# A change to a kernel

A Trainium2 kernel in Tile. Each change is traced through the code before it is run; then its result is given, and at the end why.

## The inputs

From the reference program:

~~~python
kernel_name = 'mk_adj_resnorm_d4_adj_128_860c49'
~~~

The reference program's inputs, by name, type and shape:

~~~text
x: float32 [2708, 128]
adj: float32 [2708, 2708]
L1_gnn_msg_w: float32 [128, 256]
L1_gnn_msg_b: float32 [128]
L1_gnn_upd_w: float32 [128, 256]
L1_gnn_upd_b: float32 [128]
L1_gnn_ln_w: float32 [128]
L1_gnn_ln_b: float32 [128]
L2_gnn_W: float32 [128, 128]
L2_gnn_b: float32 [128]
L2_gnn_gamma: float32 [128]
L2_gnn_beta: float32 [128]
L3_gnn_w1: float32 [4, 128, 128]
L3_gnn_w2: float32 [4, 128, 128]
L3_gnn_a: float32 [4, 128]
L3_gnn_Wlin: float32 [4, 128, 128]
L3_gnn_w: float32 [512, 128]
~~~

## The kernel

This version passes the check below. Parts that the changes do not touch are left out, as marked.

~~~python
from contextlib import ExitStack
import concourse.bass as bass
import concourse.tile as tile
from concourse import mybir
from concourse.bass import ds
from concourse.masks import make_identity
from concourse._compat import with_exitstack
FP = mybir.dt.float32
AF = mybir.ActivationFunctionType
ALU = mybir.AluOpType
AX = mybir.AxisListType
PSUM = bass.MemoryType.PSUM
P = 128
# ... lines 14 to 22 left out
I32 = mybir.dt.int32
# ... lines 24 to 26 left out
HD = HEADS * D
# ... lines 28 to 35 left out
BLOCKS3 = [
# ... lines 37 to 40 left out
KINDS = sorted({g for g, _ in BLOCKS3})
BASE3 = [4 * sum(g * j for g, j in BLOCKS3[:b]) for b in range(len(BLOCKS3))]
CHUNK3 = [4 * sum(j for _, j in BLOCKS3[:b]) for b in range(len(BLOCKS3) + 1)]
NB3 = len(BLOCKS3)
# ... lines 45 to 59 left out
def gnn_resnorm_kernel(
    ctx: ExitStack,
# ... lines 62 to 80 left out
):
# ... lines 82 to 94 left out
    def column(pool, src, name):
        t = pool.tile([P, 1], FP, name=name)
        nc.scalar.dma_start(t, src.unsqueeze(1))
# ... lines 98 to 102 left out
    def over_blocks(row):
        return row.unsqueeze(1).to_broadcast((P, NBLK, D))
    def layernorm(pool, h, dst):
# ... lines 106 to 108 left out
        nc.vector.tensor_reduce(red, h, AX.X, ALU.add)
        nc.vector.tensor_scalar(red, red, 1.0 / D, None, ALU.mult)
        nc.vector.tensor_tensor(
            h, h, red.unsqueeze(2).to_broadcast((P, NBLK, D)), ALU.subtract
        )
        nc.scalar.activation(sq, h, AF.Square)
        nc.vector.tensor_reduce(rstd, sq, AX.X, ALU.add)
# ... lines 116 to 118 left out
        nc.vector.tensor_tensor(
            dst, h, rstd.unsqueeze(2).to_broadcast((P, NBLK, D)), ALU.mult
# ... lines 121 to 162 left out
    keep = ctx.enter_context(tc.tile_pool(name="keep", bufs=1))
# ... lines 164 to 170 left out
    RW = HD + D + HEADS
    t2_dram = tables.tile([NBLK * P, RW], FP, name="t2_dram")
    ls = keep.tile([P, NBLK, LW], FP, name="ls")
    idx = keep.tile([P, NBLK, SLOTS], I32, name="idx")
    perm = keep.tile([P, NBLK], I32, name="perm")
    flag = keep.tile([P, 1], I32, name="flag")
# ... lines 177 to 180 left out
    idx3 = keep.tile([P, CHUNK3[NB3]], I32, name="idx3")
    val3 = keep.tile([P, CHUNK3[NB3]], FP, name="val3")
    rank = keep.tile([P, NBLK], I32, name="rank")
    node3 = keep.tile([P, NB3, 2], FP, name="node3")
    nc.gpsimd.memset(node3, 0.0)
    to3 = keep.tile([P, NB3], I32, name="to3")
    in32 = keep.tile([P, 1], FP, name="in32")
# ... lines 188 to 207 left out
    def rsqrt(small, n, count, v):
# ... lines 209 to 211 left out
        yi, ti = y.bitcast(I32), t.bitcast(I32)
        nc.vector.tensor_scalar(ti, v.bitcast(I32), 1, None, ALU.arith_shift_right)
        yield
        nc.vector.tensor_scalar(yi, ti, -1.0, float(0x5F3759DF), ALU.mult, ALU.add)
# ... lines 216 to 236 left out
    def deviation(small, n, count, h, sums, newton=True):
# ... lines 238 to 240 left out
        for j in range(count):
            nc.scalar.activation(
                junk[0:n], h[:, j, :], AF.Square, bias=sums[:, j : j + 1],
                accum_out=var[0:n, j : j + 1],
# ... lines 245 to 254 left out
    def normalised(small, n, count, h, sums, dst, newton=True):
# ... lines 256 to 264 left out
    graph = ExitStack()
# ... lines 266 to 268 left out
    with ExitStack() as layer:
        ring = layer.enter_context(tc.tile_pool(name="ring", bufs=RING))
        work = layer.enter_context(tc.tile_pool(name="work", bufs=1))
        small = layer.enter_context(tc.tile_pool(name="small", bufs=2))
        engine = mybir.EngineType
        hand = ExitStack()
        part = ExitStack()
        sums_ps = part.enter_context(tc.tile_pool(name="sums_ps", bufs=7, space=PSUM))
        hand.enter_context(tc.manual_schedule(engines={engine.DVE}))
# ... lines 278 to 288 left out
        places_i = work.tile([P, CAND], I32, name="places_i")
        nc.gpsimd.iota(places_i, pattern=[[-256, CAND]], base=256 * CAND, channel_multiplier=0)
        places = work.tile([P, CAND], FP, name="places")
        nc.vector.tensor_copy(places, places_i)
        node_i = work.tile([P, NBLK], I32, name="node_i")
        nc.gpsimd.iota(node_i, pattern=[[P, NBLK]], base=0, channel_multiplier=1)
# ... lines 295 to 298 left out
        for b in range(NBLK):
            nc.gpsimd.memset(caps[:, b : b + 1], float(CAPS[b]))
# ... lines 301 to 319 left out
        def clear_diagonal(part, n):
            nc.gpsimd.affine_select(
                out=part, in_=part, compare_op=ALU.not_equal, fill=0.0, base=0,
                pattern=[[-1, n]], channel_multiplier=1,
            )
        def count_and_sum(b, rows):
# ... lines 326 to 340 left out
            nc.scalar.activation(
                junk[0:n, :], rows[0:n, :], AF.Sign, accum_out=cnt[0:n, b : b + 1]
            )
        def extract(b, rows):
# ... lines 345 to 366 left out
            nc.vector.tensor_scalar(
                junk[0:n], cv[0:n], LOW, None, ALU.is_ge, ALU.add,
                accum_out=wrong[0:n, b, 1:2],
# ... lines 370 to 373 left out
            nc.vector.tensor_reduce(
                high[0:n, b : b + 1], cv[0:n].rearrange("p (s e) -> p s e", e=8)[:, :, 0],
                AX.X, ALU.max,
# ... lines 377 to 395 left out
        def ranking(g):
# ... lines 397 to 400 left out
            nc.vector.tensor_scalar(
                nkey, node[:, b0:b1], -1.0, float(b0 * P + rows - 1), ALU.mult, ALU.add
# ... lines 403 to 416 left out
            for b in range(nb):
                junk = work.tile([P, N], I8, name="junk")
                nc.scalar.activation(
                    junk[:, 0:rows], key_all, AF.Sign, bias=nkey[:, b : b + 1],
                    accum_out=above[g][:, b : b + 1],
# ... lines 422 to 428 left out
        def lists(b0, b1):
# ... lines 430 to 432 left out
            code = small.tile(shape, I32, name=f"code{nb}", tag="code", bufs=1)
            seg = small.tile(shape, I32, name=f"seg{nb}", tag="seg", bufs=1)
            low = small.tile(shape, I32, name=f"low{nb}", tag="low", bufs=1)
# ... lines 436 to 443 left out
            nc.vector.tensor_scalar(seg, seg, -1.0, float(CAND), ALU.mult, ALU.add)
            nc.vector.tensor_scalar(seg, seg, 3, None, ALU.arith_shift_right)
            nc.vector.tensor_scalar(seg, seg, float(NSEG - 1), 0.0, ALU.min, ALU.max)
            cols = rows[:, :, SLOTS + 1 : 2 * SLOTS]
            nc.vector.scalar_tensor_tensor(cols, seg, float(SEGW), low, ALU.mult, ALU.add)
            nc.vector.tensor_scalar(cols, cols, float(N - 1), 0.0, ALU.min, ALU.max)
            nc.vector.scalar_tensor_tensor(cols, v1, 0.0, cols, ALU.is_gt, ALU.mult)
            nc.vector.tensor_scalar(
                seg, seg, float(SPAN), float(127 - TOP), ALU.mult, ALU.add
# ... lines 453 to 486 left out
        def load3(b):
            k, j = BLOCKS3[b]
# ... lines 489 to 502 left out
        def spread(b, po, c0):
            g, j = BLOCKS3[b]
            c, q = P // g, 4 * j
            e = g * c
            for i, k0 in enumerate((0, SLOTS)):
                part = mine.tile([P, g, c], FP, name=f"spread{g}", tag="spread", bufs=2)
                nc.vector.tensor_tensor(
                    part,
                    lists3[:, b % 6, k0 : k0 + c].unsqueeze(1).to_broadcast((P, g, c)),
                    of_row[g].unsqueeze(2).to_broadcast((P, g, c)),
# ... lines 513 to 525 left out
            nc.vector.tensor_scalar(bad[0:n], node3[0:n, b, 0:1], float(c - 1), None, ALU.is_gt)
            nc.vector.scalar_tensor_tensor(
                bad[0:n], node3[0:n, b, 0:1], 1.0, bad[0:n], ALU.is_lt, ALU.add
            )
        kinds = small.tile([P, 32], I32, name="kinds", bufs=1)
        nc.gpsimd.iota(kinds, pattern=[[1, 32]], base=0, channel_multiplier=0)
        row_i = small.tile([P, 1], I32, name="row_i", bufs=1)
        nc.gpsimd.iota(row_i, pattern=[[1, 1]], base=0, channel_multiplier=1)
        four_i = small.tile([P, 4], I32, name="four_i", bufs=1)
        nc.gpsimd.iota(four_i, pattern=[[-32, 4]], base=0, channel_multiplier=1)
        four = small.tile([P, 4], FP, name="four", bufs=1)
        more4 = small.tile([P, 4], FP, name="more4", bufs=1)
        nc.vector.tensor_scalar(more4, four_i, 0.0, None, ALU.is_ge)
        nc.vector.scalar_tensor_tensor(four, four_i, 32.0, more4, ALU.is_lt, ALU.mult)
        nc.vector.tensor_scalar(row_i, row_i, 31, None, ALU.bitwise_and)
        nc.vector.tensor_copy(in32, row_i)
        of_row, of_chunk = {}, {}
        for g in KINDS:
            j = 32 // g
            u = small.tile([P, j, g], FP, name=f"u{g}", tag="u")
            nc.vector.tensor_scalar(
                u.rearrange("p j g -> p (j g)"), kinds[:, 0 : j * g], in32, None, ALU.is_equal
            )
            of_row[g] = keep.tile([P, g], FP, name=f"of_row{g}")
            nc.vector.tensor_reduce(of_row[g], u.rearrange("p j g -> p g j"), AX.X, ALU.add)
            w = small.tile([P, j], FP, name=f"w{g}", tag="w")
            nc.vector.tensor_reduce(w, u, AX.X, ALU.add)
            of_chunk[g] = keep.tile([P, j, 4], FP, name=f"of_chunk{g}")
            nc.vector.tensor_tensor(
                of_chunk[g], w.unsqueeze(2).to_broadcast((P, j, 4)),
                four.unsqueeze(1).to_broadcast((P, j, 4)), ALU.mult,
# ... lines 557 to 587 left out
        for b in range(SPLIT):
# ... lines 589 to 596 left out
            if b == SPLIT - 2:
                nc.vector.tensor_scalar(wrong[:, :, 4], diag, 0.0, None, ALU.is_lt)
# ... lines 599 to 611 left out
        nc.vector.tensor_scalar(zero, deg, 0.0, None, ALU.is_equal)
# ... lines 613 to 617 left out
        def layer0(b0, count, n):
# ... lines 619 to 621 left out
            for j in range(count):
# ... lines 623 to 626 left out
                nc.vector.scalar_tensor_tensor(
                    h[0:n, j, 0:f1], accs0[k][0:n, c0 : c0 + f1], deg[0:n, jb : jb + 1],
                    xs[0:n, jb, 0:f1], ALU.mult, ALU.add,
                    **({} if two else {"accum_out": sums[0:n, j : j + 1]}),
                )
                if two:
# ... lines 633 to 636 left out
                    nc.vector.tensor_reduce(sums[0:n, j : j + 1], h[0:n, j, :], AX.X, ALU.add)
            sums, v = sums[0:n, 0:count], var[0:n, 0:count]
            nc.vector.tensor_scalar(sums, sums, -1.0 / D, None, ALU.mult)
            for j in range(count):
                junk = small.tile([P, D], BF, name="ln_junk")
                nc.scalar.activation(
                    junk[0:n], h[0:n, j, :], AF.Square, bias=sums[:, j : j + 1],
                    accum_out=v[:, j : j + 1],
# ... lines 645 to 692 left out
        part.close()
        hand.close()
# ... lines 695 to 706 left out
        def messages(b, x_s, three):
# ... lines 708 to 730 left out
            for c0, c1 in chunks_of(kk):
# ... lines 732 to 739 left out
                nc.vector.tensor_tensor(
                    mk, mk, s_ps[0:n].unsqueeze(1).to_broadcast((n, kc, D)), ALU.add
# ... lines 742 to 748 left out
        def update(b, x_s, x_st, parts):
# ... lines 750 to 769 left out
            nc.vector.scalar_tensor_tensor(
                h, h, 1.0, x_s[0:n, 1, :], ALU.mult, ALU.add, accum_out=s0
# ... lines 772 to 774 left out
            nc.vector.scalar_tensor_tensor(
                h, h, rstd[0:n, 0:1], x_b[0:n], ALU.mult, ALU.add, accum_out=s1
# ... lines 777 to 785 left out
        def transposed(b, rows, cleared=False):
            r0, n = BLOCKS[b]
            junk = work.tile([P, N], I8, name="junk")
            nc.scalar.activation(
                junk[0:n, :], rows[0:n, :], AF.Relu, scale=-1.0,
                accum_out=wrong[0:n, b, 0:1],
# ... lines 792 to 821 left out
                        )
        accs2 = []
        b_row = row_on_all(keep, l2_b, "b_row")
        gamma_row = row_on_all(keep, gamma, "gamma_row")
        beta_row = row_on_all(keep, beta, "beta_row")
        def layer2(k):
            b, n = TURNS[k], BLOCKS[TURNS[k]][1]
            at = ring.tile([P, N], FP, name="at_rows", tag="rows")
            gather(at[0:n, :], at_dram, perm[0:n, b : b + 1])
            for ib in range(NBLK) if k == 0 else ORDER:
                i0, m = BLOCKS[ib]
                nc.tensor.matmul(
                    accs2[ib // 4][0:m, (ib % 4) * D : (ib % 4 + 1) * D],
                    lhsT=at[0:n, i0 : i0 + m],
                    rhs=xw[0:n, b, :],
                    start=(k == 0 and ib % 4 == 0),
                    stop=(k == NBLK - 1 and ib in (3, 7, 11, 15, 19, 20)),
                )
        def searched_again(b):
            rows, (r0, n) = load(b), BLOCKS[b]
            clear_diagonal(rows[0:n, r0 : r0 + n], n)
            return rows
        rows_of[NFULL] = searched_again(NFULL)
        again = list(range(SPLIT))
        ahead = own_row(0)
        left = list(range(SPLIT, NBLK))
        for i, b in enumerate(TURNS):
            if i == SPLIT - 2:
                sorted_lists(1)
            x_s, ahead = ahead, own_row(TURNS[i + 1]) if i + 1 < NBLK else None
            three = beside3(i)
            if i == 2 or i == SPLIT + 1:
                for b3 in beside3(i + 1):
                    load3(b3)
            for b3 in beside3(i + 2) if three or beside3(i + 1) else []:
                load3(b3)
            x_st, agg = messages(b, x_s, three)
            for _ in range(2 if i < 1 else 1):
                if left:
                    e = left.pop(0)
                    transposed(e, rows_of[e], True)
                    run(extract(e, rows_of[e]))
                    if e == SPLIT:
                        ranked(1)
                    if e == NBLK - 3:
                        run(place(SPLIT, NBLK - 2, lists(SPLIT, NBLK - 2)))
                    if e == NBLK - 1:
                        run(place(NBLK - 2, NBLK, lists(NBLK - 2, NBLK)))
            update(b, x_s, x_st, agg)
            for _ in range(2 if i in (9, 10, 11) else 1):
                if i and again:
                    e = again.pop(0)
                    transposed(e, load(e))
            if i == 11:
                accs2.extend(banks("acc2_"))
            if i >= 11:
                for k in range(2 * (i - 11), min(i, 2 * (i - 10))):
                    layer2(k)
        layer2(NBLK - 1)
        nc.vector.tensor_tensor(wrong[:, :, 1], wrong[:, :, 1], cnt, ALU.subtract)
        nc.vector.tensor_scalar(wrong[0:NREM, :, 2], high[0:NREM, :], HIGH, None, ALU.is_ge)
        nc.vector.tensor_scalar(
            wrong[:, 0:NFULL, 2], high[:, 0:NFULL], HIGH, None, ALU.is_ge
        )
        odd = work.tile([P, NBLK * 5], FP, name="odd")
        odd_sum = work.tile([P, 1], FP, name="odd_sum")
        nc.vector.tensor_scalar(
            odd, wrong.rearrange("p b k -> p (b k)"), 0.0, None, ALU.not_equal, ALU.add,
            accum_out=odd_sum,
        )
        odd3 = work.tile([P, 1], FP, name="odd3")
        nc.vector.tensor_reduce(odd3, wrong3, AX.X, ALU.add)
        nc.vector.tensor_tensor(odd_sum, odd_sum, odd3, ALU.add)
# ... lines 895 to 900 stand in the diff
        hb = work.tile([P, NBLK, D], FP, name="hb")
        x2 = work.tile([P, NBLK, D], FP, name="x2")
        nc.sync.dma_start(x2[:, 0:NFULL, :], natural(x2_dram, 0, NFULL))
        nc.sync.dma_start(x2[0:NREM, NFULL, :], x2_dram[NFULL * P : N, :])
        a_all = keep.tile([P, HEADS, D], FP, name="a_all")
        nc.scalar.dma_start(a_all, att.partition_broadcast(P))
        w1_sb = keep.tile([P, HEADS, D], FP, name="w1_s")
        nc.scalar.dma_start(w1_sb, w1.rearrange("h k o -> k h o"))
        w2_sb = work.tile([P, HEADS, D], FP, name="w2_s")
        nc.scalar.dma_start(w2_sb, w2.rearrange("h k o -> k h o"))
        w_a1 = keep.tile([P, HEADS], FP, name="w_a1")
        w_a2 = work.tile([P, HEADS], FP, name="w_a2")
        def broad(row, n, count):
            return row[0:n].unsqueeze(1).to_broadcast((n, count, D))
        ps_m = own_ps.tile([P, 512], FP, name="ps_m", tag="own")
        ps_v = tail_ps.tile([P, 512], FP, name="ps_v", tag="tail")
        for b0, count, n in quads():
            a = accs2[b0 // 4].rearrange("p (j d) -> p j d", d=D)[0:n, b0 % 4 : b0 % 4 + count]
            nc.vector.tensor_tensor(hb[0:n, b0 : b0 + count], a, broad(b_row, n, count), ALU.add)
            for b in range(b0, b0 + count):
                nc.tensor.matmul(
                    ps_m[:, 0:D], lhsT=ones[0:n, :], rhs=hb[0:n, b, :],
                    start=(b == 0), stop=(b == NBLK - 1),
                )
        for w, wa in ((w2_sb, w_a2), (w1_sb, w_a1)):
            prod = small.tile([P, HEADS, D], FP, name="w_prod")
            nc.vector.tensor_tensor(prod, w, a_all, ALU.mult)
            nc.vector.tensor_reduce(wa, prod, AX.X, ALU.add)
            nc.vector.tensor_scalar(wa, wa, 0.01, None, ALU.mult)
        mean = work.tile([P, D], FP, name="bn_mean")
        scale = work.tile([P, D], FP, name="bn_scale")
        nc.vector.tensor_scalar(mean, ps_m[:, 0:D], 1.0 / N, None, ALU.mult)
        for b0, count, n in quads():
            h = hb[0:n, b0 : b0 + count]
            sq = small.tile([P, 4, D], FP, name="bn_sq")
            nc.vector.tensor_tensor(h, h, broad(mean, n, count), ALU.subtract)
            nc.scalar.activation(sq[0:n, 0:count], h, AF.Square)
            for j in range(count):
                nc.tensor.matmul(
                    ps_v[:, 0:D], lhsT=ones[0:n, :], rhs=sq[0:n, j, :],
                    start=(b0 + j == 0), stop=(b0 + j == NBLK - 1),
                )
        sent = []
        nc.vector.tensor_scalar(scale, ps_v[:, 0:D], 1.0 / N, EPS, ALU.mult, ALU.add)
# ... lines 945 to 950 stand in the diff
            nc.vector.tensor_tensor(h, h, broad(beta_row, n, count), ALU.add)
            nc.vector.scalar_tensor_tensor(h, h, 0.2, h, ALU.mult, ALU.max)
            sums = small.tile([P, 4], FP, name="sums2")
            for j in range(count):
                nc.vector.scalar_tensor_tensor(
                    hb[0:n, b0 + j, :], hb[0:n, b0 + j, :], 1.0, x2[0:n, b0 + j, :],
                    ALU.mult, ALU.add, accum_out=sums[0:n, j : j + 1],
                )
            normalised(
                small, n, count, h, sums[0:n, 0:count], xs[0:n, b0 : b0 + count, :],
                newton=False,
            )
            w = (count - 1) * P + n
            nc.sync.dma_start(
                t2_dram[b0 * P : b0 * P + w, HD : HD + D].rearrange("(b p) w -> p b w", p=n),
                xs[0:n, b0 : b0 + count, :],
            )
            for b in range(b0, b0 + count):
                did = scatter(x3_dram, rank[0:n, b : b + 1], xs[0:n, b, :])
                for before in sent:
                    tc.declare_no_dep(
                        did, before, query=mybir.DependencyQuery.ANY_SYNC,
                        reason="each row has a place of its own",
                    )
                sent.append(did)
            pt = bank.tile([P, 512], FP, name="pt_x3", tag="bank")
            for j in range(count):
                nc.tensor.transpose(
                    pt[:, j * P : j * P + n], xs[0:n, b0 + j, :], ident[0:n, 0:n]
                )
            xt = small.tile([P, 512], FP, name="xt3")
            nc.scalar.copy(xt[:, 0:w], pt[:, 0:w])
            for j in range(count):
                at = slice(j * P, j * P + n)
                pm = bank.tile([P, 512], FP, name="pm_t", tag="bank")
                nc.tensor.matmul(pm[0:n], lhsT=xt[:, at], rhs=w2_sb, start=True, stop=True)
                pa = bank.tile([P, 512], FP, name="pa_t", tag="bank")
                nc.tensor.matmul(
                    pa[0:n, 0:HEADS], lhsT=xt[:, at], rhs=w_a2, start=True, stop=True
                )
                row = small.tile([P, HD], FP, name="t_row", bufs=4)
                nc.scalar.copy(row[0:n], pm[0:n])
                beta_t = small.tile([P, HEADS], FP, name="beta_t", bufs=4)
                nc.vector.tensor_copy(beta_t[0:n], pa[0:n, 0:HEADS])
# ... lines 995 to 1000 stand in the diff
        mine = layer.enter_context(tc.tile_pool(name="s3_mine", bufs=2))
        got = layer.enter_context(tc.tile_pool(name="s3_got", bufs=GOT))
        small = layer.enter_context(tc.tile_pool(name="s3_small", bufs=3))
        ps_z = layer.enter_context(tc.tile_pool(name="s3_ps_z", bufs=1, space=PSUM))
        ps_a = layer.enter_context(tc.tile_pool(name="s3_ps_a", bufs=1, space=PSUM))
        ps_o = layer.enter_context(tc.tile_pool(name="s3_ps_o", bufs=1, space=PSUM))
        ps_t = layer.enter_context(tc.tile_pool(name="s3_ps_t", bufs=1, space=PSUM))
        ps_m = layer.enter_context(tc.tile_pool(name="s3_ps_m", bufs=1, space=PSUM))
        layer.enter_context(
            tc.manual_schedule(engines={engine.PE, engine.DVE, engine.Activation})
        )
        wout_sb = work.tile([P, HEADS, D], FP, name="wout_s")
        nc.scalar.dma_start(wout_sb, wout.rearrange("(h k) o -> k h o", h=HEADS))
        wlin_t = []
        for hd in range(HEADS):
            raw = small.tile([P, P], FP, name="raw_wl")
            nc.scalar.dma_start(raw, wlin[hd])
            pt = ps_t.tile([P, 512], FP, name="pt_wl", tag="pt")
            nc.tensor.transpose(pt[:, 0:P], raw, ident)
            t = work.tile([P, P], FP, name=f"wlin_s{hd}")
            nc.vector.tensor_copy(t, pt[:, 0:P])
            wlin_t.append(t)
        a_99 = work.tile([P, HEADS, D], FP, name="a_99")
        nc.vector.tensor_scalar(a_99, a_all, 0.99, None, ALU.mult)
        a_ps = ps_a.tile([P, HD], FP, name="a_ps")
        nc.vector.tensor_copy(a_ps, a_99.rearrange("p h d -> p (h d)"))
        y = work.tile([P, NB3, D], FP, name="y_s")
        sums3 = work.tile([P, NB3], FP, name="sums3")
# ... lines 1029 to 1070 stand in the diff
            if w not in picks:
                picks[w] = work.tile([P, 4 * w], FP, name=f"pick{w}")
                nc.scalar.copy(
                    picks[w].rearrange("p (r w) -> p r w", r=4),
                    ident.rearrange("p (r w) -> p r w", r=4)[:, :, 0:w],
                )
            return picks[w]
        own_x = work.tile([P, 6, D], FP, name="own_x")
        nc.gpsimd.memset(own_x, 0.0)
        def own_rows(b):
            k, j = BLOCKS3[b]
            x_o = own_x[:, b % 6, :]
            for r in range(4):
                r0 = BASE3[b] + r * j * k
                nc.sync.dma_start(x_o[32 * r : 32 * r + j * k, :], x3_dram[r0 : r0 + j * k, :])
            return x_o
        own, closing, finishing, preparing, wide, sums_of = {}, [], [], [], [], {}
        few = ps_m.tile([P, 512], FP, name="few_ps")
        pds = [few[:, 32 * i : 32 * i + 32].rearrange("p (k h) -> p k h", h=HEADS) for i in (0, 1)]
        turn_ps, own_ps3, term_ps, out_ps = (
            few[:, 128:256], few[:, 64 : 64 + HEADS], few[:, 256:384], few[:, 384:512]
        )
        def wide_bank(name):
            while wide:
                yield
            wide.append(ps_t.tile([P, 512], FP, name=name, tag="pt"))
        def own_terms(b):
            g, jj = BLOCKS3[b]
            e, q = g * (P // g), 4 * jj
            x_o = own[b][0]
            nc.tensor.transpose(turn_ps, x_o, ident)
            yield
            x_ot = mine.tile([P, P], FP, name="x_ot")
            nc.scalar.copy(x_ot, turn_ps)
            yield
            yield from wide_bank("x1_ps")
            p1 = wide[0]
            nc.tensor.matmul(p1, lhsT=x_ot, rhs=w1_sb, start=True, stop=True)
            nc.tensor.matmul(own_ps3, lhsT=x_ot, rhs=w_a1, start=True, stop=True)
            yield
            x1 = mine.tile([P, HD], FP, name="x1")
            nc.scalar.copy(x1, p1)
            wide.clear()
            al = mine.tile([P, 32, HEADS], FP, name="al")
            nc.vector.tensor_tensor(
                al[:, 0:q, :],
                own_ps3.unsqueeze(1).to_broadcast((P, q, HEADS)),
                of_chunk[g].rearrange("p j r -> p (j r)")[:, 0:q].unsqueeze(2).to_broadcast(
                    (P, q, HEADS)
                ),
                ALU.mult,
            )
            yield
            nc.tensor.matmul(
                term_ps[0:e, 0 : q * HEADS], lhsT=alike[g],
                rhs=al[:, 0:q, :].rearrange("p q h -> p (q h)"), start=True, stop=True,
            )
            yield
            al_e = mine.tile([P, 32, HEADS], FP, name="al_e", bufs=4)
            nc.scalar.copy(
                al_e[0:e, 0:q, :].rearrange("p q h -> p (q h)"), term_ps[0:e, 0 : q * HEADS]
            )
            own[b] = (x_o, x1, al_e)
        def repeated(b, j, g4):
            g, _ = BLOCKS3[b]
            e = g * (P // g)
            z3 = ps_z.tile([P, 3, HD], FP, name="z3")
            z1 = ps_z.tile([P, HD], FP, name="z1")
            for r in range(4):
                rows = slice(32 * r, 32 * r + 32)
                nc.tensor.matmul(
                    z3[0:e, r, :] if r < 3 else z1[0:e],
                    lhsT=copies[g][rows, j, :], rhs=own[b][1][rows, :],
                    start=True, stop=r < 3, skip_group_check=r == 3,
                )
            nc.tensor.matmul(
                z1[0:e], lhsT=ident[0:e, 0:e], rhs=g4[0:e, 3, 0:HD],
                start=False, stop=True, skip_group_check=True,
            )
            return z3, z1
        def scores(e, r, z, a, g4, sc):
            for hd in range(HEADS):
                part_of = slice(hd * D, (hd + 1) * D)
                nc.vector.scalar_tensor_tensor(
# ... lines 1155 to 1167 stand in the diff
                        junk[0:e], g4[0:e, r, hd * D : (hd + 1) * D], AF.Identity,
                        accum_out=sc[0:e, r, hd : hd + 1],
                    )
        def rest(b, js, g4s, sc):
            g, jj = BLOCKS3[b]
            x_o, _, al = own[b]
            e, k = g * (P // g), 4 * len(js)
            s = sc[0:e, 0:k, :]
            nc.vector.tensor_tensor(s, s, al[0:e, 4 * js[0] : 4 * js[0] + k, :], ALU.add)
            for i in range(len(js)):
                s4 = sc[0:e, 4 * i : 4 * i + 4, :]
                nc.vector.tensor_tensor(s4, s4, g4s[i][0:e, :, HD + D : RW], ALU.add)
            yield
            nc.scalar.activation(s, s, AF.Tanh, scale=0.125)
            nc.scalar.activation(s, s, AF.Exp, scale=8.0)
            yield
            c0 = CHUNK3[b] + 4 * js[0]
            nc.vector.tensor_tensor(
                s, s, val3[0:e, c0 : c0 + k].unsqueeze(2).to_broadcast((e, k, HEADS)), ALU.mult
            )
            yield
            pd = pds[js[0] // 2 % 2]
            nc.tensor.matmul(
                pd[0:e, 0:k, :], lhsT=same[g][0:e, :], rhs=s, start=True, stop=True
            )
            yield
            inv = small.tile([P, 8, HEADS], FP, name="inv")
            nc.vector.reciprocal(inv[0:e, 0:k, :], pd[0:e, 0:k, :])
            nc.vector.tensor_tensor(s, s, inv[0:e, 0:k, :], ALU.mult)
            wm = small.tile([P, 8, g, HEADS], FP, name=f"wm{g}", tag="wm")
            nc.vector.tensor_tensor(
                wm[0:e, 0:k],
                mask[g][0:e].unsqueeze(1).unsqueeze(3).to_broadcast((e, k, g, HEADS)),
                s.unsqueeze(2).to_broadcast((e, k, g, HEADS)),
                ALU.mult,
            )
            yield
            if js[0] == 0:
                sums_of[b] = ps_o.tile([P, 512], FP, name="po_s")
            po = sums_of[b]
            for i, j in enumerate(js):
                for r in range(4):
                    p0 = 32 * r + j * g
                    nc.tensor.matmul(
                        po[:, p0 * HEADS : (p0 + g) * HEADS],
                        lhsT=g4s[i][0:e, r, HD : HD + D], rhs=wm[0:e, 4 * i + r, :, :],
                        start=True, stop=True,
                    )
            if js[-1] == jj - 1:
                finishing.append(finish(b, po, x_o))
        def finish(b, po, x_o):
            g, jj = BLOCKS3[b]
            w, n = jj * g, 4 * jj * g
            o_t = small.tile([P, HEADS, P], FP, name="o_ts", bufs=2)
            nc.scalar.copy(
                o_t[:, :, 0:n].rearrange("f h (r w) -> f h r w", r=4),
                po.rearrange("f (r w h) -> f h r w", r=4, h=HEADS)[:, :, :, 0:w],
            )
            yield
            yield from wide_bank("pl_s")
            pl = wide[0].rearrange("p (h i) -> p h i", h=HEADS)
            for hd in range(HEADS):
                nc.tensor.matmul(
                    pl[:, hd, 0:n], lhsT=wlin_t[hd], rhs=o_t[:, hd, 0:n], start=True, stop=True
                )
            yield
            lin = small.tile([P, HEADS, P], FP, name="lin_s", bufs=2)
            nc.scalar.activation(lin[:, :, 0:n], pl[:, :, 0:n], AF.Copy, scale=0.01)
            yield
            nc.vector.scalar_tensor_tensor(
                lin[:, :, 0:n], pl[:, :, 0:n], 1.0, lin[:, :, 0:n], ALU.mult, ALU.max
            )
            wide.clear()
            yield
            py = out_ps
            nc.tensor.matmul(
                py[0:n, 0:D],
                lhsT=chosen(w), rhs=x_o,
                start=True, stop=False,
            )
            for hd in range(HEADS):
                nc.tensor.matmul(
                    py[0:n, 0:D], lhsT=lin[:, hd, 0:n], rhs=wout_sb[:, hd, :],
                    start=False, stop=(hd == HEADS - 1),
                )
            yield
            nc.scalar.activation(
                y[0:n, b, :], py[0:n, 0:D], AF.Identity, accum_out=sums3[0:n, b : b + 1]
            )
            yield
            for b0, b1 in TOGETHER3:
                if b1 - 1 == b:
                    yield from normalised3(b0, b1)
        def normalised3(b0, b1):
            sums, v = sums3[:, b0:b1], var3[:, b0:b1]
            nc.vector.tensor_scalar(sums, sums, -1.0 / D, None, ALU.mult)
            yield
            for b in range(b0, b1):
                n = 4 * BLOCKS3[b][0] * BLOCKS3[b][1]
                junk = small.tile([P, D], FP, name="ln_junk")
                nc.scalar.activation(
                    junk[0:n], y[0:n, b, :], AF.Square, bias=sums3[0:n, b : b + 1],
                    accum_out=var3[0:n, b : b + 1],
                )
            yield
            nc.vector.tensor_scalar(v, v, 1.0 / D, EPS, ALU.mult, ALU.add)
            for _ in rsqrt(small, P, b1 - b0, v):
                pass
            yield
            for b in range(b0, b1):
                n = 4 * BLOCKS3[b][0] * BLOCKS3[b][1]
                nc.vector.tensor_scalar(
                    y[0:n, b, :], y[0:n, b, :], sums3[0:n, b : b + 1], var3[0:n, b : b + 1],
                    ALU.add, ALU.mult,
                )
                scatter(out, to3[0:n, b : b + 1], y[0:n, b, :])
        def step(early=True):
            for queue, most in ((finishing, 1), (closing, 2), (preparing, 1)):
                if queue is not preparing or early:
                    for work_of in list(queue[:most]):
                        if next(work_of, "done") == "done":
# ... lines 1289 to 1297 stand in the diff
        quads = [(b, j) for b, (_, jj) in enumerate(BLOCKS3) for j in range(jj)]
        gathered = {}
        def fetch(i):
            b, j = quads[i]
            e = BLOCKS3[b][0] * (P // BLOCKS3[b][0])
            g4 = got.tile([P, 4, RW], FP, name="g4")
            for r in range(4):
                ch = CHUNK3[b] + 4 * j + r
                gather(g4[0:e, r, :], t2_dram, idx3[0:e, ch : ch + 1])
            gathered[i] = g4
        fetch(0)
        ahead = repeated(*quads[0], gathered[0])
        for i, (b, j) in enumerate(quads):
            g, jj = BLOCKS3[b]
            e = g * (P // g)
            if j == 0:
                if b + 1 < NB3:
                    preparing.append(prepare(b + 1))
            if j % 2 == 0:
                sc, g4s = small.tile([P, 8, HEADS], FP, name="sc_s", bufs=4), []
            g4, (z3, z1) = gathered.pop(i), ahead
            g4s.append(g4)
            sc4 = sc[:, 4 * (j % 2) : 4 * (j % 2) + 4, :]
            if i + 1 < len(quads):
                fetch(i + 1)
            z = g4[0:e, 0:3, 0:HD]
            nc.vector.tensor_tensor(z, z, z3[0:e], ALU.add)
            scores(e, 3, z1, a_99.rearrange("p h d -> p (h d)"), g4, sc4[:, 3, :])
            step()
            if i + 1 < len(quads):
# ... lines 1328 to 1342 stand in the diff
        )
        nc.scalar.dma_start(x_nat[0:NREM, NFULL, 0:D], x[NFULL * P : N, :])
        with ExitStack() as layer:
            work = layer.enter_context(tc.tile_pool(name="l0", bufs=1))
            panels = layer.enter_context(tc.tile_pool(name="l0_panel", bufs=3))
            small = layer.enter_context(tc.tile_pool(name="l0_small", bufs=3))
            psum = layer.enter_context(tc.tile_pool(name="l0_ps", bufs=4, space=PSUM))
            h = work.tile([P, NBLK, D], FP, name="h0")
            nc.gpsimd.memset(h[:, NFULL, :], 0.0)
            for e0 in range(0, N, 2 * P):
                ew = min(2 * P, N - e0)
                panel = panels.tile([P, NBLK, 2 * P], FP, name="panel")
                nc.sync.dma_start(
                    panel[:, 0:NFULL, 0:ew],
                    adj[0 : NFULL * P, e0 : e0 + ew].rearrange("(b p) e -> p b e", p=P),
                )
                nc.sync.dma_start(panel[0:NREM, NFULL, 0:ew], adj[NFULL * P : N, e0 : e0 + ew])
                for o in range(0, ew, P):
                    m = min(P, ew - o)
                    eb = (e0 + o) // P
                    acc = psum.tile([P, D + 1], FP, name="acc0")
                    for b, (_, k) in enumerate(BLOCKS):
                        nc.tensor.matmul(
                            acc[0:m, :],
                            lhsT=panel[0:k, b, o : o + m],
                            rhs=x_nat[0:k, b, :],
                            start=(b == 0),
                            stop=(b == NBLK - 1),
                        )
                    deg = small.tile([P, 4], FP, name="deg")
                    nc.vector.tensor_copy(deg[0:m, 0:1], acc[0:m, D : D + 1])
                    nc.vector.tensor_scalar(
                        deg[0:m, 1:2], deg[0:m, 0:1], 0.0, None, ALU.is_equal
                    )
                    nc.vector.tensor_scalar(
                        deg[0:m, 2:3], deg[0:m, 1:2], -1.0, 1.0, ALU.mult, ALU.add
                    )
                    nc.vector.tensor_tensor(
                        deg[0:m, 3:4], deg[0:m, 0:1], deg[0:m, 1:2], ALU.add
                    )
                    nc.vector.reciprocal(deg[0:m, 3:4], deg[0:m, 3:4])
                    nc.vector.tensor_tensor(
                        deg[0:m, 3:4], deg[0:m, 3:4], deg[0:m, 2:3], ALU.mult
                    )
                    nc.vector.scalar_tensor_tensor(
                        h[0:m, eb, :],
                        acc[0:m, 0:D],
                        deg[0:m, 3:4],
                        xs[0:m, eb, :],
                        ALU.mult,
                        ALU.add,
                    )
            layernorm(work, h, xs)
        with ExitStack() as layer:
            work = layer.enter_context(tc.tile_pool(name="l1", bufs=1))
            dram = layer.enter_context(
                tc.tile_pool(name="l1_dram", bufs=1, space=bass.MemoryType.DRAM)
            )
            s_dram = dram.tile([N, D], FP, name="s_dram")
            agg = work.tile([P, NBLK, D], FP, name="agg")
            xt = None
            with ExitStack() as part:
                prep = part.enter_context(tc.tile_pool(name="l1_prep", bufs=1))
                psum = part.enter_context(tc.tile_pool(name="l1_ps0", bufs=4, space=PSUM))
                ws_t = transposed_weight(work, psum, msg_w[:, 0:D], "ws_t")
                wd_t = transposed_weight(work, psum, msg_w[:, D : 2 * D], "wd_t")
                u1_t = transposed_weight(work, psum, upd_w[:, 0:D], "u1_t")
                u2_t = transposed_weight(work, psum, upd_w[:, D : 2 * D], "u2_t")
                msgb = row_on_all(work, msg_b, "msgb")
                updb = row_on_all(work, upd_b, "updb")
                lnw = row_on_all(work, ln_w, "lnw")
                lnb = row_on_all(work, ln_b, "lnb")
                xt = transposed_x(work, psum)
                s_nat = prep.tile([P, NBLK, D], FP, name="s_nat")
# ... lines 1417 to 1433 left out
            with ExitStack() as part:
# ... lines 1435 to 1498 left out
            with ExitStack() as part:
# ... lines 1500 to 1523 left out
        with ExitStack() as layer:
# ... lines 1525 to 1532 left out
            with ExitStack() as part:
# ... lines 1534 to 1569 left out
            with ExitStack() as part:
# ... lines 1571 to 1574 left out
                nc.vector.tensor_reduce(mean, h_t, AX.X, ALU.add)
# ... lines 1576 to 1578 left out
                nc.vector.tensor_reduce(var, sq, AX.X, ALU.add)
# ... lines 1580 to 1592 left out
        with ExitStack() as layer:
# ... lines 1594 to 1605 left out
            with ExitStack() as part:
# ... lines 1607 to 1613 left out
                for hd in range(HEADS):
# ... lines 1615 to 1618 left out
                    nc.vector.tensor_scalar(
                        a_lin[:, hd, :], a_col.to_broadcast((P, 32)), 0.01, None, ALU.mult
# ... lines 1621 to 1633 left out
            with ExitStack() as part:
# ... lines 1635 to 1642 left out
                def scores(state, hd, finish_before):
                    n, quads, per = state["n"], state["quads"], state["per"]
                    x1s = state["x1s"]
                    sc = [
                        ps_s.tile([P, 512], FP, name=f"sc{c}") for c in range(len(CHUNKS))
                    ]
                    for c, (c0, cw) in enumerate(CHUNKS):
                        for q in range(quads):
                            nc.tensor.matmul(
                                sc[c][q * per : (q + 1) * per, 0:cw],
# ... lines 1653 to 1657 left out
                    for r in range(per):
# ... lines 1659 to 1674 left out
                        for c, (c0, cw) in enumerate(CHUNKS):
                            for q in range(quads):
                                nc.tensor.matmul(
                                    sc[c][q * per : (q + 1) * per, 0:cw],
# ... lines 1679 to 1684 left out
                    for c, (c0, cw) in enumerate(CHUNKS):
                        nc.scalar.activation(
                            p[0:n, c0 : c0 + cw],
                            sc[c][0:n, 0:cw],
# ... lines 1689 to 1724 left out
                        py = ps_t.tile([P, 512], FP, name="py", tag="po")
# ... lines 1726 to 1769 left out
                def attention_blocks(spans):
                    waiting = None
                    for rows, cols, n in spans:
                        state = begin(rows, cols, n)
                        for hd in range(HEADS):
                            p = scores(state, hd, waiting)
# ... lines 1776 to 1783 left out
            with ExitStack() as part:
# ... lines 1785 to 1804 left out
def kernel(**inputs):
# ... lines 1806 to 1808 left out
    from concourse import mybir as _mybir
    from concourse.bass_utils import run_bass_kernel_spmd as _run
# ... lines 1811 to 1827 left out
~~~

## The check

Each version is built for the chip and then run in the instruction-level simulator with its race detector on. The run must end, and the outputs must be finite and agree with the reference within bounds. A version can fail by a data race, a semaphore race, a deadlock, NaN or inf, wrong values, a read of memory that it has not written, or a refusal by the build. The simulator fills memory that was never written with NaN and refuses most reads of bytes that still belong to an earlier tile. Tile gives a tile its slot at its first write; tiles of one tag take their slots in the order in which the code first writes them, while other ready work may be reordered; a deadlock over slots is found when the kernel is built. The race detector takes semaphore waits and drains, with what follows from them, as order. Queue order serves between TensorE's matmuls and transposes, except in the row-tile case below; on another engine it does not order a compute instruction's write after an earlier compute instruction's read, whatever the distance. It also counts as data races, when nothing orders them, two engines on one PSUM bank and 32-partition quadrant, reads included; two matmuls from different row tiles of one tiling mode into one bank and quadrant; and two Pool instructions in which different Q7 cores both read or both write the same 16 partitions, the cores being counted from each operand's start partition. A wait on an engine's compute instruction covers its earlier compute instructions. Most reads of SBUF or PSUM bytes last written under another tensor's name are refused, padding included.

## Change 1, to the kernel above

~~~diff
--- before.py
+++ after.py
@@ -895,6 +895,8 @@
         pw = tail_ps.tile([P, 512], FP, name="pw", tag="tail")
         nc.tensor.matmul(pw[:, 0:1], lhsT=ones, rhs=odd_sum, start=True, stop=True)
         nc.vector.tensor_copy(flag, pw[:, 0:1])
+    layer3 = ExitStack()
+    ready = layer3.enter_context(tc.tile_pool(name="ready", bufs=1))
     with ExitStack() as layer:
         work = layer.enter_context(tc.tile_pool(name="bn", bufs=1))
         small = layer.enter_context(tc.tile_pool(name="bn_small", bufs=2))
@@ -945,6 +947,41 @@
         nc.scalar.activation(scale, scale, AF.Sqrt)
         nc.vector.reciprocal(scale, scale)
         nc.vector.tensor_tensor(scale, scale, gamma_row, ALU.mult)
+        jrow = ready.tile([P, 8], I32, name="jrow")
+        nc.gpsimd.iota(jrow, pattern=[[1, 8]], base=0, channel_multiplier=0)
+        copies, same, alike, mask = {}, {}, {}, {}
+        def masks(g):
+            c, js = P // g, 32 // g
+            e = g * c
+            row_of = small.tile([P, e], I32, name=f"row_of{g}", tag="row_of", bufs=2)
+            nc.gpsimd.iota(row_of, pattern=[[1, g], [0, c]], base=0, channel_multiplier=0)
+            start = small.tile([P, g], I32, name=f"start{g}", tag="start", bufs=2)
+            nc.gpsimd.iota(start, pattern=[[-c, g]], base=0, channel_multiplier=1)
+            first = small.tile([P, 8], FP, name="first", bufs=2)
+            nc.vector.tensor_scalar(first, jrow, float(-g), in32, ALU.mult, ALU.add)
+            copies[g] = ready.tile([P, js, e], FP, name=f"copies{g}")
+            for j in range(js):
+                if j % 2:
+                        nc.vector.tensor_scalar(
+                    copies[g][:, j, :], row_of, first[:, j : j + 1], None, ALU.is_equal
+                )
+            alike[g] = ready.tile([P, e], FP, name=f"alike{g}")
+            nc.vector.tensor_reduce(
+                alike[g], copies[g].rearrange("p j e -> p e j"), AX.X, ALU.add
+            )
+            after = small.tile([P, g], FP, name=f"after{g}", tag="after", bufs=2)
+            count = small.tile([P, 1], FP, name="count", bufs=2)
+            nc.vector.tensor_scalar(
+                after, start, 0.0, None, ALU.is_ge, ALU.add, accum_out=count
+            )
+            mask[g] = ready.tile([P, g], FP, name=f"mask{g}")
+            nc.vector.scalar_tensor_tensor(
+                mask[g], start, float(c), after, ALU.is_lt, ALU.mult
+            )
+            same[g] = ready.tile([P, e], FP, name=f"same{g}")
+            nc.vector.tensor_scalar(same[g], row_of, 1.0, count, ALU.add, ALU.is_equal)
+        for g in KINDS[:3]:
+            masks(g)
         for b0, count, n in quads():
             h = hb[0:n, b0 : b0 + count]
             nc.vector.tensor_tensor(h, h, broad(scale, n, count), ALU.mult)
@@ -995,6 +1032,8 @@
                 r0 = (b0 + j) * P
                 nc.sync.dma_start(t2_dram[r0 : r0 + n, 0:HD], row[0:n, :])
                 nc.sync.dma_start(t2_dram[r0 : r0 + n, HD + D : RW], beta_t[0:n, :])
+        for g in KINDS[3:]:
+            masks(g)
     graph.close()
     with ExitStack() as layer:
         work = layer.enter_context(tc.tile_pool(name="s3", bufs=1))
@@ -1029,42 +1068,7 @@
         nc.vector.memset(sums3, 0.0)
         var3 = work.tile([P, NB3], FP, name="var3")
         nc.vector.memset(var3, 1.0)
-        jrow = work.tile([P, 8], I32, name="jrow")
-        nc.gpsimd.iota(jrow, pattern=[[1, 8]], base=0, channel_multiplier=0)
-        copies, same, alike, mask, picks = {}, {}, {}, {}, {}
-        def masks(g):
-            c, js = P // g, 32 // g
-            e = g * c
-            row_of = small.tile([P, e], I32, name=f"row_of{g}", tag="row_of", bufs=2)
-            nc.gpsimd.iota(row_of, pattern=[[1, g], [0, c]], base=0, channel_multiplier=0)
-            start = small.tile([P, g], I32, name=f"start{g}", tag="start", bufs=2)
-            nc.gpsimd.iota(start, pattern=[[-c, g]], base=0, channel_multiplier=1)
-            first = small.tile([P, 8], FP, name="first", bufs=2)
-            nc.vector.tensor_scalar(first, jrow, float(-g), in32, ALU.mult, ALU.add)
-            yield
-            copies[g] = work.tile([P, js, e], FP, name=f"copies{g}")
-            for j in range(js):
-                if j % 2:
-                    yield
-                nc.vector.tensor_scalar(
-                    copies[g][:, j, :], row_of, first[:, j : j + 1], None, ALU.is_equal
-                )
-            yield
-            alike[g] = work.tile([P, e], FP, name=f"alike{g}")
-            nc.vector.tensor_reduce(
-                alike[g], copies[g].rearrange("p j e -> p e j"), AX.X, ALU.add
-            )
-            after = small.tile([P, g], FP, name=f"after{g}", tag="after", bufs=2)
-            count = small.tile([P, 1], FP, name="count", bufs=2)
-            nc.vector.tensor_scalar(
-                after, start, 0.0, None, ALU.is_ge, ALU.add, accum_out=count
-            )
-            mask[g] = work.tile([P, g], FP, name=f"mask{g}")
-            nc.vector.scalar_tensor_tensor(
-                mask[g], start, float(c), after, ALU.is_lt, ALU.mult
-            )
-            same[g] = work.tile([P, e], FP, name=f"same{g}")
-            nc.vector.tensor_scalar(same[g], row_of, 1.0, count, ALU.add, ALU.is_equal)
+        picks = {}
         def chosen(w):
             if w == 32:
                 return ident
@@ -1155,13 +1159,13 @@
                     g4[0:e, r, part_of], z[0:e, part_of], 0.0, a[0:e, part_of],
                     ALU.max, ALU.mult, accum_out=sc[0:e, hd : hd + 1],
                 )
-        def products(e, g4):
-            z = g4[0:e, 0:2, 0:HD]
+        def products(e, g4, count):
+            z = g4[0:e, 0:count, 0:HD]
             nc.vector.scalar_tensor_tensor(
-                z, z, 0.0, a_ps[0:e].unsqueeze(1).to_broadcast((e, 2, HD)), ALU.max, ALU.mult
-            )
-        def sums_of_products(e, g4, sc):
-            for r in range(2):
+                z, z, 0.0, a_ps[0:e].unsqueeze(1).to_broadcast((e, count, HD)), ALU.max, ALU.mult
+            )
+        def sums_of_products(e, g4, sc, count):
+            for r in range(count):
                 for hd in range(HEADS):
                     junk = small.tile([P, D], BF, name="sum_junk")
                     nc.scalar.activation(
@@ -1289,9 +1293,6 @@
                             queue.remove(work_of)
         def prepare(b):
             own[b] = (own_rows(b),)
-            if BLOCKS3[b][0] not in copies:
-                yield from masks(BLOCKS3[b][0])
-                yield
             yield from own_terms(b)
         for _ in prepare(0):
             pass
@@ -1328,15 +1329,18 @@
                 while quads[i + 1][0] not in own or len(own[quads[i + 1][0]]) < 3:
                     step()
                 ahead = repeated(*quads[i + 1], gathered[i + 1])
-            products(e, g4)
+            count = 2 if j % 2 else 3
+            products(e, g4, count)
             step()
-            sums_of_products(e, g4, sc4)
-            scores(e, 2, g4[:, 2, 0:HD], a_ps, g4, sc4[:, 2, :])
+            sums_of_products(e, g4, sc4, count)
+            if count == 2:
+                scores(e, 2, g4[:, 2, 0:HD], a_ps, g4, sc4[:, 2, :])
             step()
             if j % 2 or j == jj - 1:
                 closing.append(rest(b, list(range(j - j % 2, j + 1)), g4s, sc))
         while closing or finishing:
             step()
+    layer3.close()
     def dense_layers():
         nc.scalar.dma_start(
             x_nat[:, 0:NFULL, 0:D], x[0 : NFULL * P, :].rearrange("(b p) d -> p b d", p=P)
~~~

### Trace

1. The diff, hunk by hunk.
 - Hunk 1 opens `layer3` and an SBUF pool `ready` (bufs=1) before the `bn` layer.
 - Hunk 2 moves `jrow`, the four dictionaries and `masks(g)` into the `bn` layer. `masks` is now a plain function. Its temporaries come from `bn_small`; `copies`, `alike`, `mask` and `same` come from `ready`. It is called for `KINDS[:3]`.
 - Hunk 3 calls it for `KINDS[3:]` after the block loop.
 - Hunk 4 drops the old generator and keeps `picks`.
 - Hunk 5 gives `products` and `sums_of_products` a `count`.
 - Hunk 6 drops the `masks` call in `prepare`.
 - Hunk 7 sets `count = 2 if j % 2 else 3`, makes the row 2 `scores` conditional, and adds `layer3.close()`.

2. Pool nesting. `ready` is opened while `graph` is open, and `graph.close()` runs before `layer3.close()`. Does this free a pool from under a later one? The lines that enter pools into `graph` are left out. `own_ps`, `tail_ps` and `bank` are in use up to that close, and the s3 layer then asks for z3 (three banks at [P, 3, 512] fp32), z1, a_ps, po_s, the tag `pt` and few_ps, which makes 8 banks. So `graph` must hold at least the PSUM pools, a space separate from `ready`. Whether an SBUF pool sits there too cannot be told from the printed lines, so some risk of a refusal remains.

3. Space. For g = 4, `copies` takes 8 * 128 * 4 = 4096 bytes per partition; larger g takes less, as js = 32//g falls. `alike` and `same` add at most 512 bytes each per kind. The `bn` layer holds `hb` and `x2` at 22 * 128 * 4 = 11264 bytes each, plus small tiles. The growth is some kilobytes, and the full total cannot be formed, so no sum is made.

4. The head of `masks(g)`. `jrow` is written by iota before the first call. `in32` was filled by `nc.vector.tensor_copy(in32, row_i)` in the first layer and lives in `keep`. `row_of`, `start` and `first` each have a full write before their reads. `first[:, j]` = in32 - g*j. The [P, 1] scalar `in32` and the int32 input are both operands VectorE may read from SBUF. These lines hold.

5. The loop over `js`. The new text is:
 `for j in range(js):`
 `if j % 2:`
 `nc.vector.tensor_scalar(copies[g][:, j, :], row_of, first[:, j : j + 1], None, ALU.is_equal)`.
 In the old code the `if` guarded only a `yield`, and the tensor_scalar stood at loop level. In the new code the `yield` is gone and the call is the body of the `if`. Does Python accept the odd indentation? The call's first line is deeper than the `if`, and its continuation lies inside parentheses, where indentation is free. The following `alike[g] = ...` returns to the function level. So it parses, and the write is conditional.

6. By hand for a kind with g = 4, should one exist: js = 8, e = 128. At j = 0, `0 % 2` is 0 and nothing is written. At j = 1, bytes 512 to 1023 of the row are written. At j = 4 nothing is written. At j = 7, bytes 3584 to 4095 are written. For g = 8, js = 4: only j = 1 and 3. For g = 16, js = 2: only j = 1. For any g above 16, js = 1 and no slice at all is written. In every case slice j = 0 is left untouched, whatever BLOCKS3 holds in its left-out lines.

7. Could another instruction fill the even slices? `copies[g] = ready.tile([P, js, e], FP, name=f"copies{g}")` makes a fresh tile with no memset. The only other printed uses are the `tensor_reduce` and the `lhsT=copies[g][rows, j, :]` of `repeated`, both reads. The old generator, which might have written them later, is removed, and `prepare` no longer calls anything for masks. So nothing writes them.

8. The first read. `nc.vector.tensor_reduce(alike[g], copies[g].rearrange("p j e -> p e j"), AX.X, ALU.add)` reads all js slices for each e, slice 0 included. It runs in the first call, `masks(KINDS[0])`. Those bytes either were never written, and hold NaN, or were last written by a tile of the closed first layer (its `ring`, `work` or `small` pools), under another tensor's name. Both are reads of memory that this tile never wrote. A NaN path would be: slice 0 NaN, sum NaN, `alike` NaN, then `term_ps` NaN. The unwritten read itself comes before that.

9. A side case: a kind above 16 would give `copies{g}` no write at all, so the tile would have no first write to get a slot from. Whether such a kind exists stands in left-out lines; it would still be a read of an unwritten tile, perhaps reported by the build.

10. The rest of `masks`. `after` and `count` are written by one instruction with `accum_out`; `mask` and `same` are fully written before `rest` reads them. `small` inside `masks` is `bn_small` at both call places, because both calls stand before the s3 layer rebinds the name. The tags `row_of`, `start` and `after` have two slots each, and every tile's readers are in the same call, so a reused slot waits only on an earlier call's work.

11. `products` with count 3. z is `g4[0:e, 0:3, 0:HD]`, which `z + z3` wrote for three rows on VectorE. `a_ps` is one PSUM input, broadcast with a step of 0 to (e, 3, 512); one PSUM tensor input is within the VectorE rule. For even j, rows 0 to 2 are multiplied by VectorE and summed by ScalarE into `sc4[:, 0:3]`, and `scores(e, 3, ...)` fills row 3. For odd j, rows 0 and 1 go by ScalarE and row 2 by `scores`. Each of the four rows of `sc` is written once, before `rest` adds to it. A last quad with even j also gets all four. This part is sound.

12. Lifetimes. `layer3.close()` comes after the `while closing or finishing` drain, so `same`, `mask`, `alike` and `copies` outlive their readers. `picks = {}` still precedes `chosen`.

13. Weighing. The certain fault on every schedule is the missing write of the even slices of `copies[g]`, met at the first `tensor_reduce` of the first kind. The pool nesting of step 2 is only possible and rests on unseen lines. NaN in the results would be the same fault seen later. The forecast is a failure by a read of memory that was never written or belongs to another tile.

Verdict before the run: it reads memory that it has not written, or goes out of bounds (chance of passing: 2 in 100).

### Result

The version read memory that it had not written, or went out of bounds.

~~~text
RuntimeError: Attempt to read data for sbuf tensor copies4_7938 (id: 1089) accessed memory that's potentially conflicting with
  - at_rows_7751 (line 829, id: 1062)
~~~

## Trying a fix

Steps 5 to 8 of the trace found this fault. The message names `copies4_7938`, the tile of g = 4, whose even slices `if j % 2:` leaves unwritten. Its bytes still belong to `at_rows_7751`, the `layer2` tile of line 829. A repair has to write every slice before the `tensor_reduce`.

~~~diff
--- before.py
+++ after.py
@@ -962,6 +962,5 @@
             copies[g] = ready.tile([P, js, e], FP, name=f"copies{g}")
             for j in range(js):
-                if j % 2:
-                        nc.vector.tensor_scalar(
+                nc.vector.tensor_scalar(
                     copies[g][:, j, :], row_of, first[:, j : j + 1], None, ALU.is_equal
                 )
~~~

With the `if` gone, each j in `range(js)` writes its slice, so the reduction and the matmuls of `repeated` read only bytes this tile wrote. Tile sizes do not change, and the failing run already got past the build. What remains is DVE and Pool order in the moved masks, whose waits Tile supplies. A second hidden fault is possible but less likely than a pass. Chance of passing: 87 in 100.

The patched version passed the check.

The pass confirms that the slices left unwritten were the fault, and that no second fault in the change stops the check. The patched version was not run on a chip. Deleting `if j % 2:` cures the fault: every slice of `copies[g]` is written before it is read. It gives up no part of the change. The nesting of `ready` and the larger `count` passed with the rest; no run tested either alone.

## Why change 1 failed

The rule comes from the check: most reads of bytes last written under another tensor's name are refused. Before the change `if j % 2:` guarded only a `yield`, and the `tensor_scalar` stood at loop level, so each slice was written before the reduce.

A chip would be harmed too, as the code shows: `alike` would sum leftover data, and `repeated` would use unwritten slices as `lhsT`. The failing version's outputs on a chip were not run.

The trace in hindsight. Step 5 decided it, seeing the `tensor_scalar` become the body of `if j % 2:`; steps 6 to 8 took it to the unwritten slices and the first reduce. Of step 8's two cases, NaN bytes or a closed layer's tile, the message shows the second. The failing run, which got past the build, already settles step 2's doubt over `graph.close()` before `layer3.close()`, and the space that step 3 left open, as far as the check goes. Both rested on left-out lines. Step 9's kind above 16 was a conditional guess; the pass does not show whether one exists.

To carry over. When a generator is turned into a plain function, check every `if` or loop whose only body was a `yield`: see which statement it now governs, and count which slices of a fresh tile are still written before anything reads them.
